# A change to a kernel

A Trainium2 kernel in raw Bass. Each change is traced through the code before it is run; then its result is given, and at the end why.

## The inputs

The reference program's inputs, by name, type and shape:

~~~text
L0_attn_x: float32 [2, 1024, 128]
L0_attn_W_qkv: float32 [128, 384]
L0_attn_b_qkv: float32 [384]
L0_attn_W_proj: float32 [128, 128]
L0_attn_b_proj: float32 [128]
L0_ffn_gate_w: float32 [128, 16]
L0_ffn_gate_b: float32 [16]
L0_ffn_shared_wg: float32 [128, 64]
L0_ffn_shared_wu: float32 [128, 64]
L0_ffn_shared_wd: float32 [64, 128]
L0_ffn_experts_wg: float32 [16, 128, 64]
L0_ffn_experts_wu: float32 [16, 128, 64]
L0_ffn_experts_wd: float32 [16, 64, 128]
~~~

## The kernel

This version passes the check below. Parts that the changes do not touch are left out, as marked.

~~~python
from contextlib import ExitStack
import concourse.bass as bass
import numpy as np
from concourse import mybir
F32 = mybir.dt.float32
F32R = mybir.dt.float32r
BF16 = mybir.dt.bfloat16
ALU = mybir.AluOpType
ACT = mybir.ActivationFunctionType
AX_X = mybir.AxisListType.X
P = 128
B, T, C = 2, 1024, 128
H = 16
DH = C // H
NT = B * T // P
TB = T // P
E = 16
I = 64
NCH = E // 2
SLAB = 512
NS = B * T // SLAB
TPS = SLAB // P
# ... lines 23 to 29 stand in the diff
ROWS_2 = ROWS_1 + 3
SCALE = float(DH) ** -0.5
VW = 32
def slopes():
    start = 2.0 ** (-(2.0 ** -(np.log2(H) - 3)))
    return np.array([start * start ** i for i in range(H)], np.float32)
def bf16_parts(a):
    parts, rest = [], np.asarray(a, np.float64)
    for _ in range(3):
        p = rest.astype(mybir.dt.np(BF16))
        parts.append(p)
        rest = rest - p.astype(np.float64)
    return parts
def constants():
# ... lines 44 to 50 left out
    here = (blk[None, :] == j[:, None]).astype(np.float64)
    q = np.zeros((ROWS_B, H, T), bf)
    for h in range(H):
        for p, part in enumerate(bf16_parts(sl[h] * coef)):
            q[p * TB:(p + 1) * TB, h] = part
        for p, part in enumerate(bf16_parts(-sl[h] * coef * away)):
            q[(3 + p) * TB:(4 + p) * TB, h] = part
    k = np.ones((ROWS_B + 3, T), bf)
    k[0:3 * TB] = np.tile(away * here, (3, 1)).astype(bf)
# ... lines 60 to 66 stand in the diff
    return {
# ... lines 68 to 74 stand in the diff
    }
class Mem:
    pass
def allocate(nc, ctx):
    m = Mem()
    def sb(name, cols, dt=F32, rows=P):
        return ctx.enter_context(nc.sbuf_tensor(name, [rows, cols], dt))
    m.x = sb("x", NT * C)[:, :].rearrange("p (n c) -> p n c", n=NT)
# ... lines 83 to 90 left out
    m.vcur = sb("v_group", TB * GH * VW)
    m.ident = sb("identity_s", P)
    m.ident_bf = sb("identity_bf_s", P, BF16)
    m.gate_b = sb("gate_b_s", E)
    m.w_proj = sb("w_proj_s", C)
    m.b_proj = sb("b_proj_s", C)
    m.b_qk = sb("b_qk_s", 2)
    m.stats = sb("stats", NT * 6)
    m.mv = sb("mean_var", NT * 2)
    m.rs = sb("rstd", NT * 4)
    m.max_a = sb("max_off_diagonal", GH * TB)
# ... lines 102 to 114 stand in the diff
def layer_norm(m, x_n, xT, xT_low, sems):
    link_sem, var_ready, sd_ready, xn_ready, xt_psum, xt_ready, low_ready = sems
    st = m.stats[:, :].rearrange("p (n c) -> p n c", n=NT)
    mv = m.mv[:, :].rearrange("p (n c) -> p n c", n=NT)
    rs = m.rs[:, :].rearrange("p (k n) -> p k n", k=4)
    var_eps, sd, r, t = rs[:, 0], rs[:, 1], rs[:, 2], rs[:, 3]
    def on_vector(dve, link):
        for n in range(NT):
            last = dve.bn_stats(st[:, n], m.x[:, n])
        link(last)
        for n in range(NT):
            last = dve.bn_aggr(mv[:, n], st[:, n])
        link(last)
        dve.tensor_scalar(var_eps, mv[:, :, 1], EPS, None, ALU.add).then_inc(var_ready, 1)
# ... lines 129 to 134 left out
        for n in range(NT):
            dve.tensor_scalar(x_n[:, n], m.x[:, n], mv[:, n, 0:1], sd[:, n:n + 1],
                              ALU.subtract, ALU.mult).then_inc(xn_ready, 1)
    def low_on_vector(dve):
        for s in range(NS):
            cols = slice(s * SLAB, (s + 1) * SLAB)
            dve.wait_ge(xt_ready, s + 1)
            dve.tensor_tensor(xT_low[:, cols], m.ps[:, s * 512:(s + 1) * 512], xT[:, cols].bitcast(F32),
                              ALU.subtract).then_inc(low_ready, 1)
    def on_scalar(act):
        act.wait_ge(var_ready, 1)
        act.activation(sd, var_eps, ACT.Sqrt).then_inc(sd_ready, 1)
        for s in range(NS):
            act.wait_ge(xt_psum, s + 1)
            act.activation(xT[:, s * SLAB:(s + 1) * SLAB], m.ps[:, s * 512:(s + 1) * 512],
                           ACT.Copy).then_inc(xt_ready, 1)
    def on_tensor(pe):
        for s in range(NS):
            for j in range(TPS):
                n = s * TPS + j
                pe.wait_ge(xn_ready, n + 1)
                last = pe.transpose(m.ps[:, n * P:(n + 1) * P], x_n[:, n], m.ident[:, :])
            last.then_inc(xt_psum, 1)
    return on_vector, low_on_vector, on_scalar, on_tensor
class Chain:
    def __init__(self, eng, sem):
        self.eng, self.sem, self.done = eng, sem, 0
    def __call__(self, ins):
        self.done += 1
        ins.then_inc(self.sem, 1)
        self.eng.wait_ge(self.sem, self.done)
# ... lines 166 to 168 left out
def ffn_phase(nc, m, name, d, x_in, x_out):
    with ExitStack() as ctx:
        def sem(what):
            return ctx.enter_context(nc.semaphore(f"{name}_{what}"))
        def sb(what, cols, dt=F32):
            return ctx.enter_context(nc.sbuf_tensor(f"{name}_{what}_s", [P, cols], dt))[:, :]
        x_n = sb("x_n", NT * C).rearrange("p (n c) -> p n c", n=NT)
        xT = [sb(f"xT_{k}", NT * P, F32R) for k in ("high", "low")]
# ... lines 177 to 179 left out
        top = sb("top", NT * 8).rearrange("p (n e) -> p n e", n=NT)
        two = sb("two", NT * 8).rearrange("p (n e) -> p n e", n=NT)
# ... lines 182 to 184 left out
        parts = sb("parts", NT * 3 * E, BF16).rearrange("p (n k e) -> p n k e", n=NT, k=3)
# ... lines 186 to 194 left out
        ps = m.ps
        bank = [ps[:, b * 512:(b + 1) * 512] for b in range(8)]
# ... lines 197 to 202 left out
        link_s = sem("link")
# ... lines 204 to 206 left out
        parts_s, wt_psum_s, wt_s = sem("parts"), sem("wt_psum"), sem("wt")
# ... lines 208 to 213 left out
        sum_s = sem("sum")
# ... lines 215 to 219 left out
        with nc.Block() as block:
# ... lines 221 to 392 left out
            def _(pe):
# ... lines 394 to 398 left out
                for n in range(NT):
                    if n % TPS == 0:
                        pe.wait_ge(xt_low, n // TPS + 1)
                    for k, (a, b) in enumerate(PARTS2):
                        ins = pe.matmul(logit_ps[:, n], xT[b][:, n * P:(n + 1) * P], m.w_gate[a][:, :],
# ... lines 404 to 406 left out
                for n in range(NT):
                    ins = pe.transpose(wT_ps[:, n * P:(n + 1) * P],
# ... lines 409 to 411 left out
                def product(out, n_weights, s):
                    for k, (a, b) in enumerate(PARTS2):
                        ins = pe.matmul(out, m.w_gu[a][:, n_weights * P:(n_weights + 1) * P],
                                        xT[b][:, bass.ts(s, SLAB)], start=(k == 0), stop=(k == 2))
                    return ins
                def products(s, c):
# ... lines 418 to 422 left out
                    pe.matmul(wt_ps[c % 2], m.select[0:3 * E, c * P:(c + 1) * P],
                              wT[0:3 * E, bass.ts(s, SLAB)], start=True, stop=True).then_inc(up_s, 1)
                def down(s, c):
                    pe.wait_ge(hidl_s, s * N + c + 1)
                    rows = slice(0, P) if c < NCH else slice(0, I)
                    for k, (a, b) in enumerate(PARTS2):
                        ins = pe.matmul(out_ps, m.w_dn[a][rows, c * C:(c + 1) * C], hid_parts[b][c][rows],
                                        start=(c == 0 and k == 0), stop=(c == NCH and k == 2),
                                        skip_group_check=True)
                    ins.then_inc(down_s, 1)
                def turn(s):
                    pe.wait_ge(sum_s, s + 1)
                    for j in range(TPS):
                        ins = pe.transpose(shared_ps[:, j * P:(j + 1) * P], out_sb[:, j * P:(j + 1) * P],
                                           m.ident[:, :])
                    ins.then_inc(turned_s, 1)
# ... lines 439 to 463 left out
                slab(0, True, False)
                with pe.Fori(1, NS - 1) as s:
                    slab(s, False, False)
                slab(NS - 1, False, True)
# ... lines 468 to 480 stand in the diff
            return ctx.enter_context(nc.semaphore(f"qkv_{what}"))
        def sb(what, cols, dt=F32):
            return ctx.enter_context(nc.sbuf_tensor(f"qkv_{what}_s", [P, cols], dt))[:, :]
        x_n = sb("x_n", NT * C).rearrange("p (n c) -> p n c", n=NT)
        xT = sb("xT", NT * P)
# ... lines 486 to 491 stand in the diff
        qk_ps = bank[4:8] + bank[0:4]
        v_ps = bank[4:8]
# ... lines 494 to 505 stand in the diff
            return parts[:, b, w, k, at:at + SLAB]
        with nc.Block() as block:
            @block.sync
# ... lines 509 to 527 stand in the diff
            def _(act):
                ln_scalar(act)
                for n, (s, w) in enumerate(order):
                    act.wait_ge(full_s, n + 1)
                    act.activation(part(s, w, 0), rest[n % 2], ACT.Copy).then_inc(p1_s, 1)
                    act.wait_ge(r1_s, n + 1)
# ... lines 534 to 539 stand in the diff
            @block.vector
# ... lines 541 to 547 stand in the diff
                    if n >= 2:
                        dve.wait_ge(p3_s, n - 1)
                    dve.tensor_scalar(rest[n % 2], qk_ps[n], m.b_qk[:, w:w + 1], SCALE if w == 0 else 1.0,
                                      ALU.add, ALU.mult).then_inc(full_s, 1)
                full(0)
                for n, (s, w) in enumerate(order):
                    if n + 1 < len(order):
                        full(n + 1)
                    dve.wait_ge(p1_s, n + 1)
                    dve.tensor_tensor(rest[n % 2], rest[n % 2], part(s, w, 0), ALU.subtract).then_inc(r1_s, 1)
                for n in range(NT):
                    b, t = divmod(n, TB)
                    if n % TPS == 0:
                        dve.wait_ge(v_s, n // TPS + 1)
                    dve.tensor_tensor(v[:, b, :, t], v_ps[n // TPS][:, n % TPS * P:(n % TPS + 1) * P].rearrange(
                        "p (g k) -> p g k", g=H // GH), b_v.rearrange("p (g k) -> p g k", g=H // GH),
                        ALU.add).then_inc(vdone_s, 1)
            @block.tensor
# ... lines 566 to 574 stand in the diff
                        pe.wait_ge(full_s, n // TPS + 1)
                    ins = pe.matmul(v_ps[n // TPS][:, n % TPS * P:(n % TPS + 1) * P], xT[:, n * P:(n + 1) * P],
# ... lines 577 to 613 stand in the diff
        exp_s = sem("exp")
        decay_s = sem("decayed")
# ... lines 616 to 665 stand in the diff
                pool.wait_ge(vinit_s, 1)
# ... lines 667 to 673 stand in the diff
                            if not first:
                                pool.wait_ge(pv_s, g * QUADS)
                            pool.tensor_copy(v_group[:, :, :, 0:DH], m.v[:, bass.ts(g, TB * GH * DH)].rearrange(
                                "p (t j k) -> p t j k", t=TB, j=GH)).then_inc(vg_s, 1)
# ... lines 678 to 699 stand in the diff
                            act.wait_ge(pv_s, g * QUADS + q - SLOTS + 1)
                        for j in range(GH):
                            u = q * GH + j
# ... lines 703 to 882 stand in the diff
            return ctx.enter_context(nc.semaphore(f"proj_{what}"))
        yT = ctx.enter_context(nc.sbuf_tensor("yT_s", [P, NT * P], F32))[:, :]
        y = ctx.enter_context(nc.sbuf_tensor("y_tiles_s", [P, NT * P], F32))[:, :].rearrange(
            "p (b t g k) -> p b t g k", b=B, g=H // GH, t=TB)
        v = m.v[:, :].rearrange("p (b g t k) -> p b g t k", b=B, g=H // GH, t=TB)
        y_s, turned_s, yt_s, out_s, bias_s, x_s = sem("y"), sem("turned"), sem("yT"), sem("out"), sem("bias"), sem("x")
        with nc.Block() as block:
            @block.scalar
            def _(act):
                for s in range(NS):
                    act.wait_ge(turned_s, s + 1)
                    act.activation(yT[:, s * SLAB:(s + 1) * SLAB], m.ps[:, s * 512:(s + 1) * 512],
                                   ACT.Copy).then_inc(yt_s, 1)
            @block.vector
            def _(dve):
                for b in range(B):
                    dve.tensor_copy(y[:, b].rearrange("p t g k -> p g t k"), v[:, b]).then_inc(y_s, 1)
                dve.wait_ge(m.proj_loaded, 32)
                dve.tensor_tensor(m.x, m.x, m.b_proj[:, :].unsqueeze(1).to_broadcast([P, NT, C]),
                                  ALU.add).then_inc(bias_s, 1)
                dve.wait_ge(bias_s, 1)
                for s in range(NS):
                    dve.wait_ge(out_s, s + 1)
                    xs = m.x[:, s * TPS:(s + 1) * TPS]
                    dve.tensor_tensor(xs, m.ps[:, (4 + s) * 512:(5 + s) * 512].rearrange("p (n c) -> p n c", n=TPS),
                                      xs, ALU.add).then_inc(x_s, 1)
                dve.wait_ge(x_s, NS)
            @block.tensor
            def _(pe):
                for n in range(NT):
                    b, t = divmod(n, TB)
                    if t == 0:
                        pe.wait_ge(y_s, b + 1)
                    ins = pe.transpose(m.ps[:, n * P:(n + 1) * P], y[:, b, t].rearrange("p g k -> p (g k)"),
                                       m.ident[:, :])
                    if n % TPS == TPS - 1:
                        ins.then_inc(turned_s, 1)
                pe.wait_ge(m.proj_loaded, 32)
                for n in range(NT):
                    if n % TPS == 0:
                        pe.wait_ge(yt_s, n // TPS + 1)
                    ins = pe.matmul(m.ps[:, 2048 + n * P:2048 + (n + 1) * P], yT[:, n * P:(n + 1) * P],
                                    m.w_proj[:, :], start=True, stop=True)
                    if n % TPS == TPS - 1:
                        ins.then_inc(out_s, 1)
# ... lines 928 to 935 left out
_INS = ["L0_attn_x", "L0_attn_W_qkv", "L0_attn_b_qkv", "L0_attn_W_proj", "L0_attn_b_proj", "L0_ffn_gate_w",
        "L0_ffn_gate_b", "L0_ffn_shared_wg", "L0_ffn_shared_wu", "L0_ffn_shared_wd", "L0_ffn_experts_wg",
        "L0_ffn_experts_wu", "L0_ffn_experts_wd"]
def kernel(**inputs):
    import concourse.bacc as bacc
    from concourse.bass_utils import run_bass_kernel_spmd
# ... lines 942 to 947 stand in the diff
        short = name.replace("L0_ffn_", "").replace("L0_attn_", "")
        d[short] = nc.dram_tensor(key, a.shape, mybir.dt.from_np(a.dtype), kind="ExternalInput").ap()
    out = nc.dram_tensor("out_0_dram", (B, T, C), F32, kind="ExternalOutput").ap()
    tiled = "b (t p) c -> p (b t) c"
    scratch = nc.dram_tensor("parts_dram", (B, 2, 3, C, T), BF16, kind="Internal").ap()
    build(nc, d, d["x"].rearrange(tiled, p=P), out.rearrange(tiled, p=P), scratch)
    r = run_bass_kernel_spmd(nc, [arrays], core_ids=[0])
    return r.results[0]["out_0_dram"]
~~~

## The check

Each version is built for the chip and then run in the instruction-level simulator with its race detector on. The run must end, and the outputs must be finite and agree with the reference within bounds. A version can fail by a data race, a semaphore race, a deadlock, NaN or inf, wrong values, a read of memory that it has not written, or a refusal by the build. The simulator fills memory that was never written with NaN and refuses most reads of bytes that still belong to an earlier tile.

## Change 1, to the kernel above

~~~diff
--- before.py
+++ after.py
@@ -23,7 +23,8 @@
 EPS = 1e-5
 GH = 4
 NG = B * H // GH
-SPLIT = ((0, 0), (0, 1), (1, 0), (0, 2), (2, 0), (1, 1))
+SPLIT = ((0, 0), (0, 1), (0, 2), (1, 0), (1, 1), (2, 0))
+RUNS = ((0, 3), (3, 5), (5, 6))
 ROWS_D = len(SPLIT) * DH
 ROWS_B = 2 * 3 * TB
 ROWS_1 = ROWS_D + ROWS_B
@@ -60,7 +61,7 @@
     k[3 * TB:6 * TB] = np.tile(here, (3, 1)).astype(bf)
     d = np.abs(np.arange(P)[:, None] - np.arange(P)[None, :])
     table = (-0.5 * sl[None, :, None] * d[:, None, :])
-    table = table[:, np.arange((NG + 1) * GH) % H]
+    table = table[:, np.arange(NG * GH) % H]
     sel = np.zeros((3, E, NCH, 2, I), bf)
     for e in range(E):
         sel[:, e, e // 2, e % 2, :] = 0.25
@@ -68,7 +69,8 @@
         "identity": np.eye(P, dtype=np.float32),
         "identity_bf": np.eye(P).astype(bf),
         "select": sel.reshape(3 * E, NCH * P),
-        "q_bias": q.reshape(ROWS_B, H * T),
+        "q_bias": np.ascontiguousarray(q.reshape(ROWS_B, H // GH, GH, 2, T // 2).swapaxes(2, 3)
+                                       ).reshape(ROWS_B, H * T),
         "k_bias": k,
         "decay": table.reshape(P, -1).astype(np.float32),
         "decay_exp": np.exp(table).reshape(P, -1).astype(np.float32),
@@ -102,13 +104,13 @@
     m.max_b = sb("max_diagonal", GH * TB)
     m.max_parts = sb("max_parts", 3 * GH * TB, BF16)
     m.max_rows = sb("max_rows", P, BF16)
-    m.decay = sb("decay_s", GH * P)
+    m.decay = [sb(f"decay_{h}", GH * P) for h in range(2)]
     m.junk = sb("junk", 2 * P)
     m.recip = sb("recip", TB * GH)
     m.bias_loaded = ctx.enter_context(nc.semaphore("bias_loaded"))
     m.rows_0 = ctx.enter_context(nc.semaphore("rows_of_group_0"))
     m.rows = ctx.enter_context(nc.semaphore("rows_of_later_groups"))
-    m.decay_loaded = ctx.enter_context(nc.semaphore("decay_loaded"))
+    m.decay_loaded = [ctx.enter_context(nc.semaphore(f"decay_loaded_{h}")) for h in range(2)]
     m.proj_loaded = ctx.enter_context(nc.semaphore("proj_loaded"))
     m.ps = ctx.enter_context(nc.psum_tensor("psum", [P, 8 * 512], F32))
     return m
@@ -468,13 +470,25 @@
                 for c in range(N - DOWN_LAG, N):
                     down(NS - 1, c)
                 turn(NS - 1)
-def load_rows(eng, m, scratch, g, slot, done):
-    b = 0 if isinstance(g, int) and g < H // GH else 1
+ROW_INCS = 16 * 2 * len(RUNS)
+def store_q(eng, scratch, parts, b, n, done):
+    for k in range(3):
+        to = scratch[b, 0, k].rearrange("c t -> (c t)").rearrange(
+            "(e g n j t) -> n (e g) j t", e=DH, g=H // GH, n=2, j=GH)[n]
+        eng.dma_start(to, parts[:, b, 0, k, n * SLAB:(n + 1) * SLAB]).then_inc(done, 16)
+def load_rows(eng, m, scratch, b, g, groups, done):
+    size = groups * GH * T
+    at = g * GH * T
     for w, rows in enumerate((m.q, m.k)):
-        for n, which in enumerate(SPLIT):
-            channels = scratch[b, w, which[w]][bass.ts(slot, GH * DH)]
-            eng.dma_start(rows[n * DH:(n + 1) * DH, bass.ts(slot, GH * T)].rearrange("p (h t) -> p h t", h=GH),
-                          channels.rearrange("(h e) t -> e h t", e=DH)).then_inc(done, 16)
+        parts = scratch[b, w].rearrange("k (e g) c -> k e (g c)", e=DH)[:, :, at:at + size]
+        for lo, hi in RUNS:
+            first, step = SPLIT[lo][w], SPLIT[lo + 1][w] - SPLIT[lo][w] if hi - lo > 1 else 1
+            assert [x[w] for x in SPLIT[lo:hi]] == [first + step * n for n in range(hi - lo)]
+            if step:
+                source = parts[first:first + hi - lo]
+            else:
+                source = parts[first].unsqueeze(0).to_broadcast([hi - lo, DH, size])
+            eng.dma_start(rows[lo * DH:hi * DH, at:at + size], source).then_inc(done, 16)
 def qkv_phase(nc, m, d, scratch):
     with ExitStack() as ctx:
         def sem(what):
@@ -486,6 +500,7 @@
         parts = sb("parts", B * 2 * 3 * T, BF16).rearrange("p (b w k t) -> p b w k t", b=B, w=2, k=3)
         w_qkv = m.vcur[:, 0:3 * C]
         b_v = m.vcur[:, 3 * C:4 * C]
+        w_qk = m.vcur[:, 4 * C:6 * C]
         rest = [m.y[:, 0:SLAB], m.y[:, SLAB:2 * SLAB]]
         v = m.v[:, :].rearrange("p (b g t k) -> p b g t k", b=B, g=H // GH, t=TB)
         bank = [m.ps[:, b * 512:(b + 1) * 512] for b in range(8)]
@@ -494,12 +509,13 @@
         link_s = sem("link")
         ln = [link_s, sem("var"), sem("sd"), sem("xn"), sem("xt_psum"), sem("xt"), None]
         xt_ready = ln[5]
-        w_s, qk_s, v_s = sem("weights"), sem("qk_psum"), sem("v_psum")
+        w_s, w_qk_s, qk_s, v_s = sem("weights"), sem("qk_columns"), sem("qk_psum"), sem("v_psum")
         full_s = sem("full")
         p1_s, r1_s, p2_s, p3_s = sem("part1"), sem("rest1"), sem("part2"), sem("part3")
         vdone_s = sem("v_sbuf")
         stored = [sem(f"stored{b}") for b in range(B)]
         ln_vector, _, ln_scalar, ln_tensor = layer_norm(m, x_n, xT, None, ln)
+        w_incs = 16 * 3
         order = [(s, w) for s in range(NS) for w in range(2)]
         def part(s, w, k):
             b, at = s * SLAB // T, s * SLAB % T
@@ -509,19 +525,21 @@
             def _(sp):
                 sp.dma_start(w_qkv, d["W_qkv"]).then_inc(w_s, 16)
                 sp.dma_start(b_v, d["b_qkv"][2 * C:3 * C].partition_broadcast(P)).then_inc(w_s, 16)
-                for w in range(2):
-                    sp.dma_start(m.b_qk[:, w:w + 1], d["b_qkv"][w * C:(w + 1) * C].unsqueeze(1)).then_inc(w_s, 16)
-                sp.dma_start(m.decay[:, :], d["decay"][:, 0:GH * P]).then_inc(m.decay_loaded, 16)
+                sp.dma_start(m.b_qk[:, :], d["b_qk"]).then_inc(w_s, 16)
+                for h in range(2):
+                    sp.dma_start(m.decay[h][:, :], d["decay"][:, 0:GH * P]).then_inc(m.decay_loaded[h], 16)
                 for b in range(B):
-                    sp.wait_ge(p3_s, (b + 1) * len(order) // B)
-                    for w in range(2):
-                        for k in range(3):
-                            sp.dma_start(scratch[b, w, k], parts[:, b, w, k]).then_inc(stored[b], 16)
+                    for n in range(2):
+                        sp.wait_ge(p3_s, 2 * (2 * b + n) + 1)
+                        store_q(sp, scratch, parts, b, n, stored[b])
+                    sp.wait_ge(p3_s, 4 * (b + 1))
+                    sp.dma_start(scratch[b, 1].rearrange("k c t -> c k t"), parts[:, b, 1]).then_inc(stored[b], 16)
                     if b == 0:
-                        sp.wait_ge(stored[b], 16 * 6)
-                        for g in range(H // GH):
-                            load_rows(sp, m, scratch, g, g, m.rows if g else m.rows_0)
-                sp.wait_ge(stored[1], 16 * 6)
+                        sp.wait_ge(stored[b], 16 * 7)
+                        load_rows(sp, m, scratch, 0, 0, 1, m.rows_0)
+                        load_rows(sp, m, scratch, 0, 1, 1, m.rows)
+                        load_rows(sp, m, scratch, 0, 2, H // GH - 2, m.rows)
+                sp.wait_ge(stored[1], 16 * 7)
                 sp.dma_start(m.w_proj[:, :], d["W_proj"]).then_inc(m.proj_loaded, 16)
                 sp.dma_start(m.b_proj[:, :], d["b_proj"].partition_broadcast(P)).then_inc(m.proj_loaded, 16)
             @block.scalar
@@ -534,6 +552,9 @@
                     act.activation(part(s, w, 1), rest[n % 2], ACT.Copy).then_inc(p2_s, 1)
             @block.gpsimd
             def _(pool):
+                pool.wait_ge(w_s, w_incs)
+                pool.tensor_copy(w_qk.rearrange("p (w e h) -> p w h e", w=2, e=DH),
+                                 w_qkv[:, 0:2 * C].rearrange("p (w h e) -> p w h e", w=2, e=DH)).then_inc(w_qk_s, 1)
                 for n, (s, w) in enumerate(order):
                     pool.wait_ge(p2_s, n + 1)
                     pool.tensor_tensor(part(s, w, 2), rest[n % 2], part(s, w, 1), ALU.subtract).then_inc(p3_s, 1)
@@ -541,7 +562,7 @@
             def _(dve):
                 link = Chain(dve, link_s)
                 ln_vector(dve, link)
-                dve.wait_ge(w_s, 64)
+                dve.wait_ge(w_s, w_incs)
                 def full(n):
                     s, w = order[n]
                     dve.wait_ge(qk_s, n + 1)
@@ -566,9 +587,10 @@
             def _(pe):
                 ln_tensor(pe)
                 pe.wait_ge(xt_ready, NS)
-                pe.wait_ge(w_s, 64)
+                pe.wait_ge(w_s, w_incs)
+                pe.wait_ge(w_qk_s, 1)
                 for n, (s, w) in enumerate(order):
-                    pe.matmul(qk_ps[n], w_qkv[:, w * C:(w + 1) * C], xT[:, s * SLAB:(s + 1) * SLAB],
+                    pe.matmul(qk_ps[n], w_qk[:, w * C:(w + 1) * C], xT[:, s * SLAB:(s + 1) * SLAB],
                               start=True, stop=True).then_inc(qk_s, 1)
                 for n in range(NT):
                     if n % TPS == 0:
@@ -577,37 +599,83 @@
                                     w_qkv[:, 2 * C:3 * C], start=True, stop=True)
                     if n % TPS == TPS - 1:
                         ins.then_inc(v_s, 1)
-ROW_INCS = 16 * 2 * len(SPLIT)
 QUADS = 2 * TB
 UNITS = QUADS * GH
 TILES = GH * TB
-TILES_IN = [3, 3, 3, 3] + [2] * 10 + [0, 0]
-TURN = 3
-USES = TILES + 2
-RESULTS_AT = sum(TILES_IN[:TURN])
+HALF = TILES // 2
+AHEAD = TILES // 2 + 6
 LAG = 2
 SLOTS = 4
+TURN = 3
+def quad(q):
+    n, s = divmod(q, TB)
+    return (s + n * TB // 2) % TB, n
+def has_diagonal(q):
+    s, n = quad(q)
+    return s // (TB // 2) == n
+def tile_of(b):
+    return (0, AHEAD + b) if b < TILES - AHEAD else (1, b - (TILES - AHEAD))
+def tile_place(t):
+    h, r = divmod(t, HALF)
+    j, i = divmod(r, TB // 2)
+    return h, j, h * (TB // 2) + i
+LAST_TILE = (TILES - AHEAD - 1, TILES - AHEAD + HALF - 1)
+def double_uses():
+    uses = []
+    for q in range(QUADS):
+        if q == TURN:
+            uses.append(("result", 1))
+        if q == TURN + TB:
+            uses.append(("result", 0))
+        for b in (2 * q, 2 * q + 1):
+            uses.append(("tile", b))
+            if b == LAST_TILE[0] + 2:
+                uses.append(("maxima", 1))
+            if b == LAST_TILE[1] + 2:
+                uses.append(("maxima", 0))
+    return uses
+BODY_USES = double_uses()
+BEFORE_USES = [x for x in BODY_USES if x == ("maxima", 0) or (x[0] == "tile" and x[1] >= TILES - AHEAD)]
+FIRST_USES = [x for x in BODY_USES if x != ("result", 1)]
+LAST_USES = [x for x in BODY_USES if x not in BEFORE_USES] + [("result", "end")]
+def use(g, what):
+    if isinstance(g, int) and g < 1:
+        return BEFORE_USES.index(what) if g < 0 else len(BEFORE_USES) + FIRST_USES.index(what)
+    order = LAST_USES if isinstance(g, int) and g == NG - 1 else BODY_USES
+    return g * len(BODY_USES) + (len(BEFORE_USES) - 1) + order.index(what)
+def turn_of(g, what):
+    return use(g if isinstance(g, int) else 2, what) % 2
+def key_order(i):
+    half = TB // 2
+    own = [i // half * half + r for r in range(half)]
+    other = [s for s in range(TB) if s not in own]
+    if i % half < half // 2:
+        at = i % half
+        return own[at:] + own[:at] + other, 0
+    at = i % half + 1
+    return other + own[at:] + own[:at], TB - 1
 def attention_phase(nc, m, d, scratch):
+    assert len(BODY_USES) % 2 == 0
     with ExitStack() as ctx:
         def sem(what):
             return ctx.enter_context(nc.semaphore(f"att_{what}"))
         def sb(what, cols, dt=F32):
             return ctx.enter_context(nc.sbuf_tensor(f"att_{what}_s", [P, cols], dt))[:, :]
         probs = sb("probs", SLOTS * GH * SLAB).rearrange("p (s j t) -> p s j t", s=SLOTS, j=GH)
-        decay = m.decay[:, :]
         decay_exp = sb("decay_exp", GH * P)
         v_group = m.vcur[:, :].rearrange("p (t j k) -> p t j k", t=TB, j=GH)
         double = [m.ps[:, 0:1024], m.ps[:, 1024:2048]]
         score_ps = [m.ps[:, 2048:2560], m.ps[:, 2560:3072]]
         acc_ps = m.ps[:, 3072:4096]
-        parts = m.max_parts[:, :].rearrange("p (k n) -> p k n", k=3)
-        recip = m.recip[:, :].rearrange("p (t j) -> p t j", t=TB)
+        parts = m.max_parts[:, :].rearrange("p (k h n) -> p h k n", k=3, h=2)
+        recip = m.recip[:, :].rearrange("p (h t j) -> p h t j", h=2, t=TB // 2)
         vinit_s = sem("v_init")
         exp_table_s = sem("decay_exp")
-        table_s = sem("decay")
         d_ready_s = sem("double_ready")
         d_free_s = sem("double_free")
+        init_s = sem("init")
         link_s = sem("link")
+        recip_s = sem("recip")
         parts_s = sem("max_parts")
         rows_s = sem("max_rows")
         score_s = sem("scores")
@@ -616,50 +684,42 @@
         pv_s = sem("pv")
         y_s = sem("y")
         vg_s = sem("v_group")
-        def early(g):
-            return isinstance(g, int) and g < 2
-        def start_of(g):
-            return g * USES - (g if early(g) else 2)
-        def tile_use(g, t):
-            return t if t < RESULTS_AT or early(g) else t + 1
-        def maxima_use(g):
-            return USES - 2 if early(g) else USES - 1
-        def turn_of(g, n):
-            return (start_of(g) + n if early(g) else n) % 2
-        def has_diagonal(q):
-            return q // 2 // (TB // 2) == q % 2
-        def group_cols(g, start, size):
-            return bass.ds((g & 3) * (GH * T) + start, size)
+        def q_cols(base, half, j, start, size):
+            return bass.ds(base + (half * GH + j) * SLAB + start, size)
+        def k_cols(base, j, start, size):
+            return bass.ds(base + j * T + start, size)
+        def base_of(g):
+            return (g & 3) * (GH * T)
         with nc.Block() as block:
             @block.sync
             def _(sp):
-                def rows(g):
-                    sp.wait_ge(d_free_s, start_of(g) + maxima_use(g) + 1)
+                def rows(g, h, body):
+                    sp.wait_ge(d_free_s, use(body, ("maxima", h)) + 1)
                     for k in range(3):
-                        sp.dma_start(m.q[ROWS_1 + k:ROWS_1 + k + 1, group_cols(g, 0, GH * T)].rearrange(
-                            "o (n t) -> o n t", n=TILES), m.max_rows[k * TILES:(k + 1) * TILES, :]
+                        sp.dma_start(m.q[ROWS_1 + k:ROWS_1 + k + 1, q_cols(base_of(g), h, 0, 0, GH * SLAB)].rearrange(
+                            "o (n t) -> o n t", n=HALF), m.max_rows[k * TILES + h * HALF:k * TILES + (h + 1) * HALF, :]
                         ).then_inc(rows_s, 16)
+                def table(h, g):
+                    sp.dma_start(m.decay[h][:, :], table_of("decay", g)).then_inc(m.decay_loaded[h], 16)
                 def table_of(name, g):
                     return d[name][:, bass.ds(g * (GH * P), GH * P)]
-                def body(g, first, last, more_rows):
-                    if not first:
-                        sp.wait_ge(decay_s, g * TB)
-                    sp.dma_start(decay_exp, table_of("decay_exp", g)).then_inc(exp_table_s, 16)
-                    if last:
-                        return
-                    sp.wait_ge(d_free_s, start_of(g + 1) + maxima_use(g + 1))
-                    sp.dma_start(decay, table_of("decay", g + 2)).then_inc(table_s, 16)
-                    rows(g + 1)
-                    if more_rows:
-                        sp.wait_ge(m.rows, ROW_INCS * (g + 3))
-                        sp.wait_ge(score_s, (g + 1) * UNITS)
-                        load_rows(sp, m, scratch, g + H // GH, g, m.rows)
-                sp.wait_ge(d_free_s, maxima_use(0))
-                sp.dma_start(decay, table_of("decay", 1)).then_inc(table_s, 16)
-                rows(0)
+                sp.dma_start(decay_exp, table_of("decay_exp", 0)).then_inc(exp_table_s, 16)
+                rows(0, 0, -1)
+                table(0, 1)
                 for g in range(NG):
-                    body(g, g == 0, g == NG - 1, g < NG - H // GH)
-                sp.wait_ge(table_s, NG * 16)
+                    if 1 <= g <= NG - H // GH:
+                        sp.wait_ge(m.rows, ROW_INCS * (g + 1))
+                        sp.wait_ge(score_s, g * UNITS)
+                        load_rows(sp, m, scratch, 1, g - 1, 1, m.rows)
+                    rows(g, 1, g)
+                    if g == NG - 1:
+                        break
+                    table(1, g + 1)
+                    sp.wait_ge(decay_s, (g + 1) * TB)
+                    sp.dma_start(decay_exp, table_of("decay_exp", g + 1)).then_inc(exp_table_s, 16)
+                    rows(g + 1, 0, g)
+                    if g < NG - 2:
+                        table(0, g + 2)
             @block.gpsimd
             def _(pool):
                 pool.memset(m.vcur[:, :], 0.0).then_inc(vinit_s, 1)
@@ -667,7 +727,6 @@
                 pool.memset(v_group[:, :, :, DH:DH + 1], 1.0).then_inc(vinit_s, 1)
                 pool.wait_ge(vinit_s, 2)
                 def body(g, first):
-                    n = 0
                     pool.wait_ge(exp_table_s, 16 * (g + 1))
                     for q in range(QUADS):
                         if q == 1:
@@ -678,22 +737,19 @@
                         if not has_diagonal(q):
                             continue
                         pool.wait_ge(exp_s, g * UNITS + (q + 1) * GH)
-                        at = q // 2 % (TB // 2) * P
+                        at = quad(q)[0] % (TB // 2) * P
                         block_ = probs[:, q % SLOTS, :, at:at + P]
                         pool.tensor_tensor(block_, block_, decay_exp.rearrange("p (j t) -> p j t", j=GH),
                                            ALU.mult).then_inc(decay_s, 1)
-                        n += 1
-                    assert n == TB
                 body(0, True)
                 with pool.Fori(1, NG) as g:
                     body(g, False)
             @block.scalar
             def _(act):
-                def result(g):
-                    act.wait_ge(pv_s, (g + 1) * QUADS)
-                    for n in range(2):
-                        act.activation(m.y[:, n * SLAB:(n + 1) * SLAB], acc_ps[:, n * SLAB:(n + 1) * SLAB],
-                                       ACT.Copy).then_inc(y_s, 1)
+                def result(g, h):
+                    act.wait_ge(pv_s, g * QUADS + (h + 1) * TB)
+                    act.activation(m.y[:, h * SLAB:(h + 1) * SLAB], acc_ps[:, h * SLAB:(h + 1) * SLAB],
+                                   ACT.Copy).then_inc(y_s, 1)
                 def body(g, first):
                     for q in range(QUADS):
                         if not first or q >= SLOTS:
@@ -703,180 +759,193 @@
                             act.wait_ge(score_s, g * UNITS + u + 1)
                             act.activation(probs[:, q % SLOTS, j], score_ps[u % 2], ACT.Exp).then_inc(exp_s, 1)
                         if q == LAG - 1 and not first:
-                            result(g - 1)
+                            result(g - 1, 1)
+                        if q == TB + LAG - 1:
+                            result(g, 0)
                 body(0, True)
                 with act.Fori(1, NG) as g:
                     body(g, False)
-                result(NG - 1)
+                result(NG - 1, 1)
             @block.vector
             def _(dve):
-                link = Chain(dve, link_s)
-                dve.wait_ge(m.decay_loaded, 16)
-                def tile(g, t):
-                    n = tile_use(g, t)
-                    u = start_of(g) + n
+                def tile(g, b):
+                    ahead, t = tile_of(b)
+                    h, j, i = tile_place(t)
+                    u = use(g, ("tile", b))
                     dve.wait_ge(d_ready_s, u + 1)
-                    ps = double[turn_of(g, n)]
-                    j = t // TB
-                    if t == 0 and not (isinstance(g, int) and g == 0):
-                        dve.wait_ge(table_s, 16 * g)
+                    turn = turn_of(g, ("tile", b))
+                    ps = double[turn]
+                    if t % HALF == 0:
+                        dve.wait_ge(m.decay_loaded[h], 16 * (g + ahead + 1))
                     if not isinstance(u, int) or u > 1:
                         dve.wait_ge(d_free_s, u - 1)
-                    dve.tensor_reduce(m.max_a[:, t:t + 1], ps[:, 0:T - P], AX_X, ALU.max)
+                    at = key_order(i)[1]
+                    dve.tensor_reduce(m.max_a[:, t:t + 1], ps[:, P:T] if at == 0 else ps[:, 0:T - P], AX_X, ALU.max)
                     dve.tensor_tensor_reduce(
-                        m.junk[:, turn_of(g, n) * P:(turn_of(g, n) + 1) * P], ps[:, T - P:T],
-                        decay[:, j * P:(j + 1) * P], 1.0, -3.0e38, ALU.add, ALU.max,
+                        m.junk[:, turn * P:(turn + 1) * P], ps[:, at * P:(at + 1) * P],
+                        m.decay[h][:, j * P:(j + 1) * P], 1.0, -3.0e38, ALU.add, ALU.max,
                         m.max_b[:, t:t + 1]).then_inc(d_free_s, 1)
-                def split(g):
-                    u = start_of(g) + maxima_use(g)
-                    k = split_links(g)
-                    dve.wait_ge(d_free_s, u)
-                    dve.tensor_tensor(m.max_a[:, :], m.max_a[:, :], m.max_b[:, :], ALU.max).then_inc(link_s, 1)
+                def split(g, h, body):
+                    k = (2 * g + h) * 4
+                    top = m.max_a[:, h * HALF:(h + 1) * HALF]
+                    rest = m.max_b[:, h * HALF:(h + 1) * HALF]
+                    dve.wait_ge(d_free_s, use(body, ("tile", LAST_TILE[1 - h])) + 1)
+                    dve.tensor_tensor(top, top, rest, ALU.max).then_inc(link_s, 1)
                     dve.wait_ge(link_s, k + 1)
-                    dve.tensor_scalar(parts[:, 0], m.max_a[:, :], -1.0, None, ALU.mult).then_inc(link_s, 1)
+                    dve.tensor_scalar(parts[:, h, 0], top, -1.0, None, ALU.mult).then_inc(link_s, 1)
                     dve.wait_ge(link_s, k + 2)
-                    dve.scalar_tensor_tensor(m.max_b[:, :], m.max_a[:, :], -1.0, parts[:, 0],
-                                             ALU.mult, ALU.subtract).then_inc(link_s, 1)
+                    dve.scalar_tensor_tensor(rest, top, -1.0, parts[:, h, 0], ALU.mult, ALU.subtract).then_inc(link_s, 1)
                     dve.wait_ge(link_s, k + 3)
-                    dve.tensor_copy(parts[:, 1], m.max_b[:, :]).then_inc(link_s, 1)
+                    dve.tensor_copy(parts[:, h, 1], rest).then_inc(link_s, 1)
                     dve.wait_ge(link_s, k + 4)
-                    dve.tensor_tensor(parts[:, 2], m.max_b[:, :], parts[:, 1], ALU.subtract).then_inc(parts_s, 1)
-                    dve.wait_ge(d_ready_s, u + 1)
+                    dve.tensor_tensor(parts[:, h, 2], rest, parts[:, h, 1], ALU.subtract).then_inc(parts_s, 1)
+                def maxima(g, h, body):
+                    what = ("maxima", h)
+                    dve.wait_ge(d_ready_s, use(body, what) + 1)
+                    if not (isinstance(g, int) and g == 0 and h == 0):
+                        dve.wait_ge(rows_s, 48 * (2 * g + h))
+                    dve.tensor_copy(m.max_rows[0:3 * TILES, :], double[turn_of(body, what)][
+                        0:3 * TILES, 0:P // 2].bitcast(BF16)).then_inc(d_free_s, 1)
+                def result(g, h, body, what):
+                    dve.wait_ge(d_ready_s, use(body, what) + 1)
                     if not isinstance(g, int) or g > 0:
-                        dve.wait_ge(rows_s, g * 48)
-                    dve.tensor_copy(m.max_rows[0:3 * TILES, :], double[turn_of(g, maxima_use(g))][
-                        0:3 * TILES, 0:P // 2].bitcast(BF16)).then_inc(d_free_s, 1)
-                def split_links(g):
-                    return 4 * g if early(g) else 5 * g - 1
-                def result(g, u, turn, links):
-                    dve.wait_ge(d_ready_s, u + 1)
-                    ps = double[turn].rearrange("p (t j k) -> p t j k", t=TB, j=GH)
-                    dve.reciprocal(recip, ps[:, :, :, DH]).then_inc(link_s, 1)
-                    dve.wait_ge(link_s, links + 1)
-                    dve.tensor_tensor(m.v[:, bass.ts(g, TB * GH * DH)].rearrange("p (t j k) -> p t j k", t=TB, j=GH),
-                                      ps[:, :, :, 0:DH], recip.unsqueeze(3).to_broadcast([P, TB, GH, DH]),
-                                      ALU.mult).then_inc(d_free_s, 1)
-                def body(g, first, last):
-                    t = 0
-                    for q in range(QUADS):
-                        if q == TURN and last:
-                            result(g - 1, start_of(NG), turn_of(NG, 0), split_links(NG) - 1)
-                        elif q == TURN and not first:
-                            result(g - 1, start_of(g + 1) + RESULTS_AT, turn_of(g + 1, RESULTS_AT),
-                                   split_links(g + 1) - 1)
-                        if last:
-                            continue
-                        for _ in range(TILES_IN[q]):
-                            tile(g + 1, t)
-                            t += 1
-                    if not last:
-                        split(g + 1)
-                for t in range(TILES):
-                    tile(0, t)
-                split(0)
-                body(0, True, False)
+                        dve.wait_ge(d_free_s, use(body, what))
+                    ps = double[turn_of(body, what)][:, 0:SLAB].rearrange("p (t j k) -> p t j k", t=TB // 2, j=GH)
+                    dve.reciprocal(recip[:, h], ps[:, :, :, DH]).then_inc(recip_s, 1)
+                    dve.wait_ge(recip_s, 2 * g + h + 1)
+                    dve.tensor_tensor(m.v[:, bass.ts(g, TB * GH * DH)].rearrange(
+                        "p (h t j k) -> p h t j k", h=2, t=TB // 2, j=GH)[:, h],
+                        ps[:, :, :, 0:DH], recip[:, h].unsqueeze(3).to_broadcast([P, TB // 2, GH, DH]),
+                        ALU.mult).then_inc(d_free_s, 1)
+                def body(g, uses):
+                    for kind, which in uses:
+                        if kind == "result":
+                            result(g - which, which, g, (kind, which))
+                        elif kind == "maxima":
+                            maxima(g + 1 - which, which, g)
+                        else:
+                            tile(g, which)
+                            if which in LAST_TILE:
+                                h = 1 - LAST_TILE.index(which)
+                                split(g + 1 - h, h, g)
+                dve.memset(m.max_parts[:, :], 0.0).then_inc(init_s, 1)
+                dve.wait_ge(init_s, 1)
+                body(-1, BEFORE_USES)
+                body(0, FIRST_USES)
                 with dve.Fori(1, NG - 1) as g:
-                    body(g, False, False)
-                body(NG - 1, False, True)
-                dve.wait_ge(d_free_s, start_of(NG) + 1)
-                result(NG - 1, start_of(NG) + 1, turn_of(NG, 1), split_links(NG))
+                    body(g, BODY_USES)
+                body(NG - 1, LAST_USES[:-1])
+                result(NG - 1, 1, NG - 1, LAST_USES[-1])
             @block.tensor
             def _(pe):
-                def double_free(g, n):
-                    u = start_of(g) + n
+                def double_free(g, what):
+                    u = use(g, what)
                     if not isinstance(u, int) or u > 1:
                         pe.wait_ge(d_free_s, u - 1)
-                def tile(g, t):
-                    n = tile_use(g, t)
-                    double_free(g, n)
-                    j, i = divmod(t, TB)
-                    order = [s for s in range(TB) if s != i] + [i]
-                    at = 0
-                    while at < TB:
+                def tile(g, b, bank, base):
+                    ahead, t = tile_of(b)
+                    h, j, i = tile_place(t)
+                    if bank == 0:
+                        double_free(g, ("tile", b))
+                    order = key_order(i)[0]
+                    at, end = bank * TB // 2, (bank + 1) * TB // 2
+                    while at < end:
                         size = 1
-                        while (at + size) % (TB // 2) and order[at + size:] and order[at + size] == order[at] + size:
+                        while at + size < end and order[at + size] == order[at] + size:
                             size += 1
-                        ins = pe.matmul(double[turn_of(g, n)][:, at * P:(at + size) * P],
-                                        m.q[0:ROWS_1, group_cols(g, j * T + i * P, P)],
-                                        m.k[0:ROWS_1, group_cols(g, j * T + order[at] * P, size * P)],
+                        ins = pe.matmul(double[turn_of(g, ("tile", b))][:, at * P:(at + size) * P],
+                                        m.q[0:ROWS_1, q_cols(base[ahead], h, j, i % (TB // 2) * P, P)],
+                                        m.k[0:ROWS_1, k_cols(base[ahead], j, order[at] * P, size * P)],
                                         start=True, stop=True)
                         at += size
+                    if bank == 1:
+                        ins.then_inc(d_ready_s, 1)
+                def maxima(g, h, body):
+                    double_free(body, ("maxima", h))
+                    pe.wait_ge(parts_s, 2 * g + h + 1)
+                    pe.transpose(double[turn_of(body, ("maxima", h))][0:3 * TILES, 0:P // 2].bitcast(BF16),
+                                 m.max_parts[:, :], m.ident_bf[:, :]).then_inc(d_ready_s, 1)
+                def result(g, h, body, what):
+                    double_free(body, what)
+                    pe.wait_ge(y_s, 2 * g + h + 1)
+                    for t in range(TB // 2):
+                        ins = pe.transpose(double[turn_of(body, what)][:, t * P:(t + 1) * P],
+                                           m.y[:, h * SLAB + t * P:h * SLAB + (t + 1) * P], m.ident[:, :])
                     ins.then_inc(d_ready_s, 1)
-                def maxima(g):
-                    double_free(g, maxima_use(g))
-                    pe.wait_ge(parts_s, g + 1)
-                    pe.transpose(double[turn_of(g, maxima_use(g))][0:3 * TILES, 0:P // 2].bitcast(BF16),
-                                 m.max_parts[:, :], m.ident_bf[:, :]).then_inc(d_ready_s, 1)
-                def result(g, u_group, n):
-                    double_free(u_group, n)
-                    pe.wait_ge(y_s, 2 * (g + 1))
-                    for t in range(TB):
-                        ins = pe.transpose(double[turn_of(u_group, n)][:, t * P:(t + 1) * P], m.y[:, t * P:(t + 1) * P],
-                                           m.ident[:, :])
-                    ins.then_inc(d_ready_s, 1)
-                def scores(g, q, j):
+                def scores(g, q, j, base):
                     u = q * GH + j
-                    s, n = divmod(q, 2)
+                    s, n = quad(q)
                     if not isinstance(g, int) or g > 0 or u >= 2:
                         pe.wait_ge(exp_s, g * UNITS + u - 1)
-                    pe.matmul(score_ps[u % 2], m.k[0:ROWS_2, group_cols(g, j * T + s * P, P)],
-                              m.q[0:ROWS_2, group_cols(g, j * T + n * SLAB, SLAB)],
+                    pe.matmul(score_ps[u % 2], m.k[0:ROWS_2, k_cols(base, j, s * P, P)],
+                              m.q[0:ROWS_2, q_cols(base, n, j, 0, SLAB)],
                               start=True, stop=True).then_inc(score_s, 1)
                 def pv(g, q):
-                    s, n = divmod(q, 2)
+                    s, n = quad(q)
                     if has_diagonal(q):
                         pe.wait_ge(decay_s, g * TB + sum(has_diagonal(x) for x in range(q + 1)))
                     else:
                         pe.wait_ge(exp_s, g * UNITS + (q + 1) * GH)
                     if q == 0:
                         pe.wait_ge(vg_s, g + 1)
-                        if not isinstance(g, int) or g > 0:
-                            pe.wait_ge(y_s, 2 * g)
+                    if q % TB == 0 and (not isinstance(g, int) or g > 0):
+                        pe.wait_ge(y_s, 2 * g - 1 + n)
                     for j in range(GH):
                         ins = pe.matmul(acc_ps[32 * j:32 * (j + 1), n * SLAB:(n + 1) * SLAB], v_group[:, s, j],
-                                        probs[:, q % SLOTS, j], start=(s == 0), stop=(s == TB - 1),
+                                        probs[:, q % SLOTS, j], start=(q % TB == 0), stop=(q % TB == TB - 1),
                                         skip_group_check=True)
                     ins.then_inc(pv_s, 1)
-                def body(g, first, last):
-                    t = 0
+                base_regs = [pe.alloc_register(f"base_{k}") for k in range(2)]
+                def body(g, uses, first):
                     for q in range(QUADS):
-                        if q == 0:
-                            pe.wait_ge(rows_s, 48 * (g + 1))
-                            if first:
-                                pe.wait_ge(m.rows, ROW_INCS * 3)
-                            elif not last:
-                                pe.wait_ge(m.rows, ROW_INCS * (g + 1))
-                        if q == TURN and not first:
-                            if last:
-                                result(g - 1, NG, 0)
-                            else:
-                                result(g - 1, g + 1, RESULTS_AT)
-                        todo = 0 if last else TILES_IN[q]
-                        for j in range(GH):
-                            scores(g, q, j)
-                            if j == 2:
-                                if q >= LAG:
-                                    pv(g, q - LAG)
-                                elif not first:
-                                    pv(g - 1, QUADS - LAG + q)
-                            elif todo > 0:
-                                tile(g + 1, t)
-                                t += 1
-                                todo -= 1
-                        if q == QUADS - 2 and not last:
-                            maxima(g + 1)
+                        if q % 4 == 0:
+                            base = [base_of(g + ahead) for ahead in range(2)]
+                            if not isinstance(g, int):
+                                for k, x in enumerate(base):
+                                    pe.reg_mov(base_regs[k], x)
+                                base = [pe.snap(x, min_val=0, max_val=(H // GH - 1) * GH * T) for x in base_regs]
+                        if q % TB == 0:
+                            pe.wait_ge(rows_s, 48 * (2 * g + q // TB + 1))
+                        if q == (TILES - AHEAD) // 2 and ("maxima", 0) in uses:
+                            pe.wait_ge(m.rows, ROW_INCS * (2 if first else g))
+                        h = 1 if q == TURN else 0
+                        if q % TB == TURN and ("result", h) in uses:
+                            result(g - h, h, g, ("result", h))
+                        two = [("tile", b) in uses for b in (2 * q, 2 * q + 1)]
+                        scores(g, q, 0, base[0])
+                        if two[0]:
+                            tile(g, 2 * q, 0, base)
+                        scores(g, q, 1, base[0])
+                        if two[0]:
+                            tile(g, 2 * q, 1, base)
+                        if two[1]:
+                            tile(g, 2 * q + 1, 0, base)
+                        scores(g, q, 2, base[0])
+                        if two[1]:
+                            tile(g, 2 * q + 1, 1, base)
+                        scores(g, q, 3, base[0])
+                        if q >= LAG:
+                            pv(g, q - LAG)
+                        elif not first:
+                            pv(g - 1, QUADS - LAG + q)
+                        for h in range(2):
+                            if ("maxima", h) in uses and LAST_TILE[1 - h] + 2 == 2 * q + 1:
+                                maxima(g + 1 - h, h, g)
                 pe.wait_ge(m.bias_loaded, 16 * 2)
                 pe.wait_ge(m.rows_0, ROW_INCS)
-                for t in range(TILES):
-                    tile(0, t)
-                maxima(0)
-                body(0, True, False)
+                for kind, which in BEFORE_USES:
+                    if kind == "tile":
+                        for bank in range(2):
+                            tile(-1, which, bank, (None, base_of(0)))
+                    else:
+                        maxima(0, 0, -1)
+                body(0, FIRST_USES, True)
                 with pe.Fori(1, NG - 1) as g:
-                    body(g, False, False)
-                body(NG - 1, False, True)
+                    body(g, BODY_USES, False)
+                body(NG - 1, LAST_USES, False)
                 for q in range(QUADS - LAG, QUADS):
                     pv(NG - 1, q)
-                result(NG - 1, NG, 1)
+                result(NG - 1, 1, NG - 1, LAST_USES[-1])
 def project_phase(nc, m):
     with ExitStack() as ctx:
         def sem(what):
@@ -942,6 +1011,8 @@
     nc = bacc.Bacc("TRN2", target_bir_lowering=False, num_devices=1)
     arrays, d = {}, {}
     given = {k: np.ascontiguousarray(inputs[k]) for k in _INS}
+    given["L0_attn_b_qk"] = np.ascontiguousarray(
+        given["L0_attn_b_qkv"][:2 * C].reshape(2, H, DH).transpose(2, 1, 0).reshape(C, 2))
     for name, a in {**given, **constants()}.items():
         key = f"in_{name}_dram"
         arrays[key] = a
~~~

### Trace

1. Hunks in order.
 - SPLIT is reordered and RUNS added.
 - The decay table shrinks to NG*GH heads, and `q_bias` gets a half-major layout.
 - `m.decay` and `decay_loaded` become pairs.
 - `store_q` is new and `load_rows` is rewritten over `scratch`.
 - QKV gains `w_qk` (vcur columns 512:768), `w_qk_s` and `w_incs`, a merged `b_qk` load, and new store waits.
 - Attention gains the use tables, `quad`, `key_order`, two maxima per group, half results, `recip_s`, `init_s` and base registers.
 - The kernel gains host input `b_qk`.

2. Channel order. The Pool copy maps (w h e) to (w e h), so the channel becomes p = e*16 + h. Host `b_qk` uses `transpose(2, 1, 0)`, giving row e*16 + h. Pool reads `w_qkv` after `w_s` 48, and three DMAs post 48. PE waits `w_qk_s` 1. V weights stay in `w_qkv[:, 2C:3C]`, and vcur has 8*4*32 = 1024 columns, so 768 fits.

3. Stores. `order` index of (s,0) is 2s. `p3_s` at 2*(2b+n)+1 covers slab 2b+n of q, and 4(b+1) covers k of both slabs. Per b there are 6+1 DMAs, matching 16*7. The q layout is flat (e g n j t) with strides 16384, 4096, 2048, 512, 1, and (e g) merges. Source [128,512] and target [32,4,512] hold the same elements in the same order, since p = (e g j). Does the builder refuse unequal shapes? Passing code already pairs [1,32,128] with [32,128]; this is weaker evidence for a split dim, so a small doubt remains.

4. Loads. `parts` takes e stride 16384 and offset g*4096. For q that lands at n*2048 + j*512 + t, which is `q_cols`; for k it is j*1024 + t, which is `k_cols`. RUNS: q parts 000/11/2, k parts 012/01/0, equal to SPLIT, so the asserts hold. Six DMAs make ROW_INCS = 96. Host `q_bias` swaps j and half the same way.

5. `m.rows` counts. QKV issues 192 (group 1, then groups 2-3 together). PE body 0 at q = 5 waits 192; bodies 1 and 2 wait 96 and 192, already met. Body 3 needs group 4: sp at g=1 adds 96, giving 288 = 96*3. Body 6 waits 576 = 192 + 4*96. Sp waits 96*(g+1) before each new load, so two later loads never mix their increments. Is slot g-1 still read when overwritten? Sp waits `score_s` g*64. The last score of body g-1 follows tiles 30 and 31 on PE, and the Trainium skill's tensor page says matmuls start and complete in program order.

6. Use numbering. AHEAD = 22, LAST_TILE = (9, 25). BODY indices: tiles 0-5 at 0-5, result1 6, tiles 6-11 at 7-12, maxima1 13, tiles 12-21 at 14-23, result0 24, tiles 22-27 at 25-30, maxima0 31, tiles 28-31 at 32-35. The length is 36, even. BEFORE has 23 and FIRST 35, so body 0 is 23..57 and body 1 starts at 36+22 = 58. PE emits result1 before q=3, maxima1 after q=5 (tile 11), result0 before q=11, maxima0 after q=13 (tile 27): the same order as DVE. LAST is tiles 0-5, result1, 6-9, maxima1, result0, end, and both engines follow it. Parity in loops uses g=2, valid because 36 is even.

7. Double buffer. PE waits `d_free_s` u-1 before use u, so use u-2 is freed. A tile spans two banks; `d_ready_s` rises only after bank 1. Diagonal placement: i%4 in {0,1} puts block i first; i%4 = 2 gives own[3],0,1,2, last i; i%4 = 3 gives own, last i. The reduce takes the other 896 columns. Correct.

8. Maxima. Does a transpose read unwritten or changing `max_parts`? DVE memsets it and waits `init_s` before anything else. `split(g,1)` comes after DVE's `maxima(g,0)` waited on `d_ready_s`, so the earlier transpose has finished. Tiles 10 and 11, between split and maxima, write columns of the other half. `link_s` runs 4 per split with k = (2g+h)*4; `parts_s` is 2g+h+1. `max_rows` is rewritten only after `rows_s` 48*(2g+h), so the DMAs of the previous half have ended.

9. Decay tables. The first h=0 tile of group G waits 16*(G+1), likewise h=1 at b=26. `table(h, ...)` follows `rows`, which waits for the maxima use, later than the last tile reading that table. The last loads are `table(0,7)` at g=5 and `table(1,7)` at g=6. The table has 32 heads, so group 7 is in bounds.

10. Row waits. PE waits 48*(2g+1) at q=0 and 48*(2g+2) at q=8. Maxima1 is at q=5 and maxima0 at q=13 of the body before. Sp between them waits `decay_s` (g+1)*8; diagonals fall at q 0-3 and 8-11, finished without the next rows. No cycle.

11. Results. ACT writes half 0 after q=9 (pv(g,7) is issued by PE in q=9) and half 1 after the next body's q=1. At PE q=2, j=1 needs 8 exps, and j=2 needs the ninth, after ACT's result, which needs only pv(g-1,15), issued at q=1. `acc_ps` reuse: `y_s` 2g-1+n is exactly the evacuation of that half. `m.y` reuse: result(g,h) waits a pv issued after the earlier transpose. Halves sit in banks 6 and 7, so ACT's read meets no PE write in its bank. `recip_s` is 2g+h+1 in order. Writing `m.v` of group g follows pv(g,·), which waited `vg_s` g+1.

12. Pool and exp. The copy of `v_group` at q=1 waits pv(g-1,15), issued by PE at its q=1. The exp table for g+1 comes after all `decay_s` of g. `at` is s%4 blocks, right for n = 0 and 1.

13. Registers. `base_regs` are rewritten with the same value four times per body and read through `snap`; the limit 12288 equals 3*4096. Space grows by 2 KiB a partition for the second decay buffer, small.

14. Weighing: no ordering fault was met. The riskiest access is the whole-tile transpose of `max_parts` while the other half changes, closed by `dve.wait_ge(d_ready_s, use(body, what) + 1)`. The remaining doubt is a builder refusal of the reshaped DMAs. The forecast is a pass.

Verdict before the run: it passes the check (chance of passing: 82 in 100).

### Result

The version passed the check.

## Why change 1 passed

A near version deadlocked:

~~~text
DeadlockException: Deadlock detected!
simulate(): machine quiescent with 7 timeline(s) still parked — deadlock:
  The program has branches, so an instruction said to be still to come may never run.
  Core 0: PE is stuck at I-8378 (FusedRegOps, just after kernel.py:889): rows_of_later_groups (Sem102) is 480 and must be >= 576. Everything found on this core that adds to it has run; SP I-1654 (DMACopy, kernel.py:490) is the last in program order.
[cut]
~~~

From that version to this one (the hunks that bear on the fault; 14 others are left out):

~~~diff
--- before.py
+++ after.py
@@ -537,5 +538,6 @@
                         sp.wait_ge(stored[b], 16 * 7)
                         load_rows(sp, m, scratch, 0, 0, 1, m.rows_0)
-                        load_rows(sp, m, scratch, 0, 1, H // GH - 1, m.rows)
+                        load_rows(sp, m, scratch, 0, 1, 1, m.rows)
+                        load_rows(sp, m, scratch, 0, 2, H // GH - 2, m.rows)
                 sp.wait_ge(stored[1], 16 * 7)
                 sp.dma_start(m.w_proj[:, :], d["W_proj"]).then_inc(m.proj_loaded, 16)
@@ -706,5 +709,5 @@
                 for g in range(NG):
                     if 1 <= g <= NG - H // GH:
-                        sp.wait_ge(m.rows, ROW_INCS * g)
+                        sp.wait_ge(m.rows, ROW_INCS * (g + 1))
                         sp.wait_ge(score_s, g * UNITS)
                         load_rows(sp, m, scratch, 1, g - 1, 1, m.rows)
@@ -891,26 +896,33 @@
                                         skip_group_check=True)
                     ins.then_inc(pv_s, 1)
+                base_regs = [pe.alloc_register(f"base_{k}") for k in range(2)]
                 def body(g, uses, first):
                     for q in range(QUADS):
+                        if q % 4 == 0:
+                            base = [base_of(g + ahead) for ahead in range(2)]
+                            if not isinstance(g, int):
+                                for k, x in enumerate(base):
+                                    pe.reg_mov(base_regs[k], x)
+                                base = [pe.snap(x, min_val=0, max_val=(H // GH - 1) * GH * T) for x in base_regs]
                         if q % TB == 0:
                             pe.wait_ge(rows_s, 48 * (2 * g + q // TB + 1))
                         if q == (TILES - AHEAD) // 2 and ("maxima", 0) in uses:
-                            pe.wait_ge(m.rows, ROW_INCS * (1 if first else g))
+                            pe.wait_ge(m.rows, ROW_INCS * (2 if first else g))
                         h = 1 if q == TURN else 0
                         if q % TB == TURN and ("result", h) in uses:
                             result(g - h, h, g, ("result", h))
                         two = [("tile", b) in uses for b in (2 * q, 2 * q + 1)]
-                        scores(g, q, 0)
+                        scores(g, q, 0, base[0])
                         if two[0]:
-                            tile(g, 2 * q, 0)
-                        scores(g, q, 1)
+                            tile(g, 2 * q, 0, base)
+                        scores(g, q, 1, base[0])
                         if two[0]:
-                            tile(g, 2 * q, 1)
+                            tile(g, 2 * q, 1, base)
                         if two[1]:
-                            tile(g, 2 * q + 1, 0)
-                        scores(g, q, 2)
+                            tile(g, 2 * q + 1, 0, base)
+                        scores(g, q, 2, base[0])
                         if two[1]:
-                            tile(g, 2 * q + 1, 1)
-                        scores(g, q, 3)
+                            tile(g, 2 * q + 1, 1, base)
+                        scores(g, q, 3, base[0])
                         if q >= LAG:
                             pv(g, q - LAG)
~~~

The easiest place to break was the count on `m.rows`. In body g the PE queue waits for `ROW_INCS * (2 if first else g)` on it, and `ROW_INCS` is 96. The last body holding `("maxima", 0)` is g = 6, so that wait asks for 576. Sync adds four groups at g = 1 to 4, or 384, so the QKV phase must supply 192. It does so with two calls: `load_rows(sp, m, scratch, 0, 1, 1, m.rows)` and `load_rows(sp, m, scratch, 0, 2, H // GH - 2, m.rows)`. A call posts 96 however many groups it moves.

The near version moved groups 1 to 3 in one call, `load_rows(sp, m, scratch, 0, 1, H // GH - 1, m.rows)`, which gave 96 + 384 = 480. Its message says exactly that: the semaphore "is 480 and must be >= 576", and everything that adds to it has run. Its bodies up to g = 5 could still be met, the last at 480.

This version also raises the sync wait to `ROW_INCS * (g + 1)` and the first PE wait to 2, keeping each wait in step with the two calls: 192 after QKV, 288 after group 4, 576 after group 7. The rule comes from the code's own counts, and the message confirms it.

On a chip. No chip run of this version is shown, and a pass in the simulator leaves that open.

The trace in hindsight. The forecast was right. Step 5 decided it: it counted 192 from the two QKV calls, 288 for group 4 and 576 at body 6, which is the very sum the near version missed by 96. The result settles the doubt in steps 3 and 14 over the build: the reshaped store in `store_q` was accepted. Step 14 named the `max_parts` transpose as the riskiest access rather than the count; the memset and the `d_ready_s` wait it relied on are in the code.

To carry over. When a change merges or splits DMA calls that increment a counted semaphore, add up every increment the program can post and compare the total with the largest wait in the last loop trip; here a load of three groups counts the same as a load of one.
